# A change to a kernel

A Trainium2 kernel in raw Bass. Each change is traced through the code before it is run; then its result is given, and at the end why.

## The inputs

The reference program's inputs, by name, type and shape:

~~~text
x: float32 [3125, 256]
src: int32 [100000]
dst: int32 [100000]
edge_attr_128: float32 [100000, 128]
edge_weight: float32 [100000]
edge_weight_n2: float32 [100000]
L0_gnn_W1: float32 [256, 256]
L0_gnn_W2: float32 [256, 256]
L1_gnn_Wn: float32 [256, 256]
L1_gnn_bn: float32 [256]
L1_gnn_We: float32 [256, 128]
L1_gnn_be: float32 [256]
L1_gnn_attn: float32 [1, 1, 256]
L2_gnn_gamma: float32 [256]
L2_gnn_beta: float32 [256]
L2_gnn_W_in: float32 [256, 256]
L2_gnn_b_in: float32 [256]
L2_gnn_W_out: float32 [256, 256]
L2_gnn_b_out: float32 [256]
L2_gnn_W_x2i: float32 [512, 512]
L2_gnn_b_x2i: float32 [512]
L2_gnn_W_h2h: float32 [256, 512]
L3_gnn_W_conv: float32 [256, 128]
L3_gnn_b_conv: float32 [128]
L3_gnn_W_lin: float32 [128, 64]
L3_gnn_b_lin: float32 [64]
L3_gnn_W_dec1: float32 [64, 128]
L3_gnn_b_dec1: float32 [128]
L3_gnn_W_dec2: float32 [128, 256]
L3_gnn_b_dec2: float32 [256]
~~~

## The kernel

This version passes the check below. Parts that the changes do not touch are left out, as marked.

~~~python
import concourse.bass as bass
from concourse import mybir
from contextlib import ExitStack
fp32 = mybir.dt.float32
bf16 = mybir.dt.bfloat16
i32 = mybir.dt.int32
fp32r = mybir.dt.float32r
ALU = mybir.AluOpType
ACT = mybir.ActivationFunctionType
AX = mybir.AxisListType
ds = bass.ds
N = 3125
E = 100000
D = 256
DE = 128
P = 125
# ... lines 17 to 25 left out
S = 128
# ... lines 27 to 60 left out
    def sem(self, j):
        return self.sems[j % len(self.sems)]
# ... lines 63 to 70 left out
    def __init__(self, eng, sem, start=0):
        self.eng, self.sem, self.start, self.n = eng, sem, start, 0
# ... lines 73 to 85 left out
    def sem(self, name):
        self.sems.append(self.ctx.enter_context(self.nc.semaphore(f"{self.tag}_{name}")))
        return self.sems[-1]
# ... lines 89 to 165 left out
C = 8
GP = E // (C * P)
def phase_count(nc, k, src, dst, w_in, w_out, we, be, attn, A, B, X):
    ctx = ExitStack()
    with ctx:
        a = Scope(nc, ctx, "cnt")
        f = k["front"]
        flat = (lambda t: t[0:GP, :, :].rearrange("g b n -> g (b n)"))
# ... lines 174 to 176 left out
        dbr, sbr = a.sb("dbr", [GP, C * P], bf16), a.sb("sbr", [GP, C * P], bf16)
        raws, rawd = a.sb("raws", [GP, C * P], i32), a.sb("rawd", [GP, C * P], i32)
# ... lines 179 to 183 left out
        we_sb, bec = a.sb("we_sb", [128, 2, DE]), a.sb("bec", [128, 2])
# ... lines 185 to 189 left out
        turns, least, mine = a.sb("turns", [1, 1]), a.sb("least", [GP, 1]), a.sb("mine", [GP, NB])
# ... lines 191 to 205 left out
        with nc.Block() as block:
            @block.sync
            def _(sp):
                sp.dma_start(rawd[:, :], dst.rearrange("(g n) -> g n", g=GP)).then_inc(raw_in, 16)
                sp.dma_start(raws[:, :], src.rearrange("(g n) -> g n", g=GP)).then_inc(raw_in, 16)
                sp.dma_start(win, w_in.rearrange("(g n) -> g n", g=GP)).then_inc(rest_in, 16)
                sp.dma_start(wout, w_out.rearrange("(g n) -> g n", g=GP)).then_inc(rest_in, 16)
# ... lines 213 to 256 left out
            def _(dve):
# ... lines 258 to 271 left out
                for t, (blk, bf) in enumerate((("dblk", dbf), ("sblk", sbf))):
                    dve.wait_ge(turned, t + 1)
                    plane = pT[0:P, 8 * t:8 * t + 8, 0:GP].rearrange("p j g -> p g j")
# ... lines 275 to 277 left out
                for q in range(5):
                    if q >= 2:
                        dve.wait_ge(counted, q - 1)
                    v.tensor_tensor(ohd[:, q % 2, :, :], dbf[:, Q * q:Q * q + Q].unsqueeze(2).to_broadcast([P, Q, NB]),
                                    f["io25"][0:P, :].unsqueeze(1).to_broadcast([P, Q, NB]), ALU.is_equal)
# ... lines 283 to 285 left out
                    if q == 0:
                        chain(v.tensor_reduce(least[:, :], dblkg, AX.X, ALU.min))
                        v.tensor_scalar(mine[:, :], f["io25"][0:GP, :], least[:, :], f["gp1"][0:GP, :], ALU.is_ge, ALU.mult
# ... lines 289 to 294 left out
                chain(v.tensor_reduce(f["last"][:, :], pF[0:NB, 0:GP], AX.X, ALU.max))
                chain(v.tensor_scalar(f["last"][:, :], f["last"][:, :], 1.0, 2.0, ALU.max, ALU.add))
                dve.wait_ge(vdone, 1)
                chain(v.tensor_copy(f["vrow"][:, :], pV[0:P, 0:DE]))
# ... lines 299 to 313 left out
                chain(v.tensor_tensor_scan(inc[:, :], one25[:, :], most[:, :], 0.0, ALU.mult, ALU.add))
                chain(v.tensor_tensor(first[:, :], inc[:, :], most[:, :], ALU.subtract))
                dve.wait_ge(prefixed, 1)
                chain(v.tensor_copy(k["group_start"][0:1, 0:NB + 1], pK[0:1, 128:128 + NB + 1]))
                chain(v.tensor_scalar(turns[:, :], pK[0:1, 128 + NB:129 + NB], (RING + 1) / 2.0, 1.0 / RING, ALU.add, ALU.mult))
                chain(v.tensor_scalar(turns[:, :], turns[:, :], MAGIC, None, ALU.add))
                chain(v.tensor_scalar(k["group_start"][0:1, 30:31], turns[:, :], -MAGIC, None, ALU.add))
                chain(v.tensor_scalar(k["group_start"][0:1, 29:30], turns[:, :], -MAGIC, -1.0, ALU.add, ALU.add))
                chain(v.tensor_scalar(spare[:, 0:1], pK[0:1, 128 + NB:129 + NB], 2.0, FILL // 2 + 2.0 * RING + 2 - FILL * FILLS, ALU.mult, ALU.add))
                chain(v.tensor_scalar(spare[:, 0:1], spare[:, 0:1], 1.0 / FILL, MAGIC, ALU.mult, ALU.add))
                chain(v.tensor_scalar(k["group_start"][0:1, 31:32], spare[:, 0:1], -MAGIC, 1.0, ALU.add, ALU.max))
                dve.sem_inc(started, 1)
                chain(v.tensor_copy(g0[:, :], pK[0:NB, 256:257]))
                chain(v.scalar_tensor_tensor(first[:, :], g0[:, :].to_broadcast([NB, HALF]), 2.0, first[:, :], ALU.mult, ALU.add))
                chain(v.tensor_scalar(f["base"][:, :].rearrange("d (f j) -> d f j", f=HALF),
                                      first[:, :].unsqueeze(2).to_broadcast([NB, HALF, HALF]), float(L), -float(L * MID), ALU.mult, ALU.add))
                fifth, sblk = f["fifth"], f["sblk"]
                chain(v.tensor_scalar(fifth[:, :], sblk, -float(HALF // 2), 1.0 / HALF, ALU.add, ALU.mult))
                chain(v.tensor_scalar(fifth[:, :], fifth[:, :], MAGIC, None, ALU.add))
                chain(v.tensor_scalar(fifth[:, :], fifth[:, :], -MAGIC, -float(HALF), ALU.add, ALU.mult))
                chain(v.tensor_tensor(fifth[:, :], fifth[:, :], sblk, ALU.add))
                chain(v.tensor_scalar(fifth[:, :], fifth[:, :], P / 2.0 * NCA + HALF * MID, None, ALU.add))
            @block.scalar
            def _(act):
                for t, (rows, plane) in enumerate(((dbr, dblkg), (sbr, sblkg))):
                    act.wait_ge(split, t + 1)
                    nc.scalar.copy(rows[:, :].rearrange("g (j p) -> g j p", j=C), by_node(plane)).then_inc(rowed, 1)
                for t, field in ((2, DST), (3, SRC), (4, WIN), (5, WOUT)):
                    act.wait_ge(turned, t + 1)
                    s = 8 * (t % 2)
                    nc.scalar.copy(stage[:, :, field].rearrange("p (g j) -> p g j", j=C),
                                   pT[0:P, s:s + 8, 0:GP].rearrange("p j g -> p g j")).then_inc(fields_out, 1)
            @block.tensor
            def _(pe):
                t_ = nc.tensor
                pe.wait_ge(consts, CONSTS)
                for t, plane in enumerate(planes):
                    if t < 2:
                        pe.wait_ge(split, t + 1)
                    elif t < 4:
                        pe.wait_ge(moded, t - 1)
                    else:
                        pe.wait_ge(rest_in, 5 * 16)
                    if t >= 2:
                        pe.wait_ge(blocks_out if t < 4 else fields_out, t % 2 + 1)
                    for j in range(C):
                        ins = t_.transpose(pT[0:P, 8 * (t % 2) + j, 0:GP], by_node(plane)[:, j, :], k["ident"][0:GP, 0:GP])
                    ins.then_inc(turned, 1)
                pe.wait_ge(mined, 1)
                t_.transpose(pF[0:NB, 0:GP], mine[:, :], k["ident"][0:GP, 0:GP]).then_inc(flipped, 1)
                pe.wait_ge(spread, 1)
                for t in range(2):
                    t_.matmul(pV[0:P, 0:DE], attnb[:, t, :], we_sb[:, t, :], start=(t == 0), stop=(t == 1))
                for t in range(2):
                    ins = t_.matmul(pV[0:P, 256:257], attnb[:, t, :], bec[:, t:t + 1], start=(t == 0), stop=(t == 1))
                ins.then_inc(vdone, 1)
                for q in range(5):
                    pe.wait_ge(hot, q + 1)
                    if q == 0:
                        t_.matmul(pM[0:P, 0:P], k["zeros_bf"][0:P, 0:P], k["zeros_bf"][0:P, 0:P], start=True, stop=False,
                                  skip_group_check=True)
                    for c in range(0, Q, 5):
                        ins = t_.matmul(pM[0:P, 0:P], ohd[:, q % 2, c:c + 5, :].rearrange("p c b -> p (c b)"),
                                        ohs[:, q % 2, :, c:c + 5].rearrange("p b c -> p c b"), start=False,
                                        stop=(q == 4 and c + 5 == Q), skip_group_check=True)
                    ins.then_inc(counted, 1)
                pe.wait_ge(m5ed, 1)
                for j in range(5):
                    ins = t_.matmul(pK[0:NB, 0:NB], k["ident"][0:P, NB * j:NB * j + NB], m5[:, NB * j:NB * j + NB],
                                    start=(j == 0), stop=(j == 4))
                ins.then_inc(summed, 1)
                pe.wait_ge(grouped, 1)
                t_.matmul(pK[0:1, 128:128 + NB + 1], f["grp"][:, :], ptri[:, 0:NB + 1], start=True, stop=True)
                t_.matmul(pK[0:NB, 256:257], ptri[:, 0:NB], f["grp"][:, :], start=True, stop=True).then_inc(prefixed, 1)
        clear_semaphores(nc, a)
UNROLL, SLOT, KINDS = 8, 4, 3
def phase_front(nc, k, edge_attr, A, X):
    ctx = ExitStack()
    with ctx:
        b = Scope(nc, ctx, "put")
# ... lines 394 to 400 stand in the diff
        planes = b.sb("planes", [2 * NB, 2, CP], bf16)
        mine, theirs = b.sb("mine", [K, 2, C, P], bf16), b.sb("theirs", [K, 2, C + 1, W2], bf16)
        io50, col = b.sb("io50", [K, 1]), b.sb("col", [K, 6])
        ohd, ohs = b.sb("ohd", [P, 4, C, NB], bf16), b.sb("ohs", [P, 4, C, NB], bf16)
        eye, minus = b.sb("eye", [NB, NB], bf16), b.sb("minus", [NB, NB], bf16)
        hit = b.sb("hit", [P, C, 2 * NB])
        pos, order, dot = (b.sb(n, [P, 4, C]) for n in ("pos", "order", "dot"))
        spot, chk = b.sb("spot", [P, 2 * C]), b.sb("chk", [P, 2 * C])
        index = b.sb("index", [P, EC], i32)
        words_in, hot = b.sb("words_in", [L, UNROLL, HALF, F]), b.sb("hot", [L, SLOT, 2, HALF * S], bf16)
        hot_of = hot[:, :, :, :].rearrange("l r t (c n) -> l r t c n", n=S)
        left_in, left_out = b.sb("left_in", [L, HALF, S]), b.sb("left_out", [L, HALF, S])
        right_in, right_out = b.sb("right_in", [L, HALF, P]), b.sb("right_out", [L, HALF, P])
        T = b.sb("T", [L, 2, KINDS * HALF, P])
        rows5, part, pick5, floor5 = b.sb("rows5", [P, HALF, P]), b.sb("part", [P, P]), b.sb("pick5", [P, NB]), b.sb("floor5", [P, 1])
        deg, root = b.sb("deg", [P, NB]), b.sb("root", [P, NB])
        ended = b.sb("ended", [NB, 1])
        acc, begun, starts = (af[0:NB, 1600 + 1000 * q:1600 + 1000 * q + w] for q, w in enumerate((NUA, NUA, NB * HALF + 1)))
        row_at, rq = (af[0:1, 4400 + 1000 * q:4400 + 1000 * q + NUA] for q in range(2))
        ps = b.ps("ps", [128, 4096])
        pC = [ps[0:NB, 512 * h:512 * h + NB * (C + 1)] for h in range(2)]
        pL = [ps[0:P, 1024 + 1024 * t:2048 + 1024 * t].rearrange("p (c n) -> p c n", c=C // 2) for t in range(2)]
        pR, pN = (ps[:, 1024 * q:1024 * q + 1024].rearrange("p (h n) -> p h n", h=2) for q in range(2))
        pS, pH = ps[:, 3072:3584], ps[:, 0:512]
        blocks_in, loaded = [b.sem(f"blocks_in{h}") for h in range(2)], [b.sem(f"loaded{h}") for h in range(2)]
# ... lines 426 to 432 stand in the diff
            b.sem(n) for n in ("rooted", "listed", "rowed", "needed", "begun_at", "tabled", "list_chain", "tallied", "shifted"))
        hots, cast, kept, rights, outs, moved, passed = (
            b.sem(n) for n in ("hots", "cast", "kept", "rights", "outs", "moved", "passed"))
        counted_in, summed_in, summed_out = (b.sem(n) for n in ("counted_in", "summed_in", "summed_out"))
        fetched = [b.sem(f"fetched{r}") for r in range(UNROLL)]
        saved = [b.sem(f"saved{r}") for r in range(SLOT)]
        stored = [b.sem(f"stored{r}") for r in range(2)]
        slots = k["slots"].rearrange("l c f -> (l c) f")
        AHEAD = 2
        HEAD = 8
        TURNS = GP // 4
        def blocks(eng, step):
            def bound(b):
                return eng.value_load(k["block_start"][0:1, ds(b, 1)], min_val=0, max_val=NU)
            def some(i, n):
                u0, u1 = bound(2 * HALF * i), bound(2 * HALF * i + 1)
                for m in range(n):
                    b = 2 * HALF * i + m
                    last = isinstance(b, int) and b == NB * HALF - 1
                    u0, u1 = u1, step(b, m, i, u0, u1, lambda: None if last else bound(b + 2) if m + 1 < n else None)
            with eng.Fori(0, NB // 2) as i:
                some(i, 2 * HALF)
            some(NB // 2, HALF)
        with nc.Block() as block:
            @block.sync
            def _(sp):
                ea_v = edge_attr.rearrange("(g p j) k -> g p (j k)", p=P, j=C)
                with sp.Fori(0, TURNS) as i:
                    for u in range(4):
                        g, h = 4 * i + u, u % 2
                        sp.wait_ge(rows_hot, g - 1 + HEAD)
                        for t, plane in enumerate((k["dblk_rows"], k["sblk_rows"])):
                            sp.dma_start(planes[NB * t:NB * t + NB, h, :], plane[ds(g, 1), :].to_broadcast([NB, CP])
                                         ).then_inc(blocks_in[h], 16)
                        sp.wait_ge(dotted, g - 1 + HEAD)
                        for rows_of in EVEN:
                            sp.dma_start(ea[rows_of, h, :, :].rearrange("p c k -> p (c k)"),
                                         ea_v[ds(g, 1), rows_of, :].rearrange("o p n -> (o p) n")).then_inc(loaded[h], 16)
                def fetch(u, r):
                    need = sp.value_load(f["need_at"][0:1, ds(u, 1)], min_val=3, max_val=GP + 2)
                    sp.wait_ge(progress, need)
                    sp.dma_start(words_in[:, r, :, :], k["slots"][:, ds(HALF * u, HALF), :]).then_inc(fetched[r], 16)
                sp.wait_ge(tabled, 1)
                for sem in saved:
                    sp.sem_inc(sem, 32)
                for u in range(AHEAD):
                    fetch(u, u)
                turns = turns_of(sp, k)
                with sp.Fori(0, turns) as i:
                    for j in range(UNROLL):
                        u = UNROLL * i + j
                        sp.wait_ge(kept, u + 1)
                        fetch(u + AHEAD, (j + AHEAD) % UNROLL)
                        sp.wait_ge(hots, u + 1)
                        for t in (SRC, DST):
                            sp.dma_start(k["hot"][t][ds(u, 1)].rearrange("o p n -> (o p) n"), hot[:, j % SLOT, t, :]
                                         ).then_inc(saved[j % SLOT], 16)
                turns = turns_of(sp, k)
                for j in range(SLOT):
                    sp.wait_ge(saved[j], 64 * turns + 32)
                for j in range(AHEAD):
                    sp.wait_ge(fetched[j], 16 * turns + 16)
                sp.sem_inc(passed, 1)
                sp.wait_ge(tallied, 1)
                for q in range(HALF):
                    sp.dma_start(rows5[NB * q:NB * q + NB, :, :].rearrange("p t n -> p (t n)"),
                                 k["counts"][:, P, q * PB * P:(q + 1) * PB * P]).then_inc(tallied, 16)
            @block.vector
            def _(dve):
                v = nc.vector
                def row_hots(i, u):
                    g, h = 4 * i + u, u % 2
                    dve.wait_ge(blocks_in[h], 32 * (2 * i + u // 2) + 32)
                    dve.wait_ge(looked, 2 * g - 2 + HEAD)
                    v.tensor_scalar(mine[0:2 * NB, h, :, :].rearrange("b c n -> b (c n)"), planes[:, h, :], io50[0:2 * NB, :],
                                    None, ALU.is_equal)
                    v.tensor_scalar(theirs[0:2 * NB, h, 0:C, 0:P], planes[:, h, :].rearrange("b (c n) -> b c n", c=C),
                                    io50[0:2 * NB, :], 256.0, ALU.is_equal, ALU.mult).then_inc(rows_hot, 1)
                def column_hots(i, u):
                    g = 4 * i + u
                    dve.wait_ge(counted, g - 3 + HEAD)
                    for hots_of, blk in ((ohd, dblk), (ohs, sblk)):
                        ins = v.tensor_tensor(hots_of[:, u, :, :], blk[:, ds(g * C, C)].unsqueeze(2).to_broadcast([P, C, NB]),
                                              io25[0:P, :].unsqueeze(1).to_broadcast([P, C, NB]), ALU.is_equal)
                    ins.then_inc(cols_hot, 1)
                def edge_dot(i, u):
# ... lines 519 to 528 stand in the diff
                        half = slice(C // 2 * t, C // 2 * t + C // 2)
                        dve.wait_ge(looked, 2 * g + t + 1 + HEAD)
                        v.tensor_tensor(hit[:, half, :].rearrange("p c (t s) -> p c t s", t=2),
                                        pL[t][:, :, P:W2].rearrange("p c (t s) -> p c t s", t=2),
                                        ohs[:, u, half, :].unsqueeze(2).to_broadcast([P, C // 2, 2, NB]), ALU.mult
                                        ).then_inc(picked, 1)
                    dve.wait_ge(picked, 2 * g + 2 + HEAD)
                    chain(v.tensor_reduce(pos[:, u, :], hit[:, :, :], AX.X, ALU.add))
                def place(chain, i, u):
                    g = 4 * i + u
                    both = (lambda t: t[:, u:u + 2, :].rearrange("p h c -> p (h c)"))
                    dve.wait_ge(ranked, 2 * g + 4 + HEAD)
                    chain(v.scalar_tensor_tensor(spot[:, :], both(order), 0.5, both(pos), ALU.mult, ALU.add))
                    chain(v.tensor_scalar(chk[:, :], spot[:, :], (P - L + 1) / 2.0, 1.0 / L, ALU.add, ALU.mult))
                    chain(v.tensor_scalar(chk[:, :], chk[:, :], MAGIC, None, ALU.add))
                    chain(v.tensor_scalar(chk[:, :], chk[:, :], -MAGIC, None, ALU.add))
                    chain(v.scalar_tensor_tensor(spot[:, :], chk[:, :], -float(L), spot[:, :], ALU.mult, ALU.add))
                    chain(v.scalar_tensor_tensor(chk[:, :], chk[:, :], float(HALF), f["fifth"][:, ds(g * C, 2 * C)], ALU.mult, ALU.add))
                    v.scalar_tensor_tensor(index[:, ds(g * C, 2 * C)], spot[:, :], float(NCA), chk[:, :], ALU.mult, ALU.add
                                           ).then_inc(placed, 2)
                def turn(chain, i, first, last):
                    for u in range(4):
                        row_hots(i, u)
                        if not (last and u >= 2):
                            column_hots(i + (u + 2) // 4, (u + 2) % 4)
                        edge_dot(i, u)
                        if not (first and u == 0):
                            pick(chain, i - (u == 0), (u - 1) % 4)
                        if u == 1 and not first:
                            place(chain, i - 1, 2)
                        if u == 3:
                            place(chain, i, 0)
                for sem in (rows_hot, cols_hot, dotted, picked, placed):
                    dve.sem_inc(sem, HEAD)
                chain = Chain(dve, dve_chain)
                chain(v.memset(theirs[:, :, :, :], 0.0))
                chain(v.tensor_scalar(io50[:, :], iop[0:K, :], float(NB), -float(NB), ALU.is_ge, ALU.mult))
                chain(v.tensor_tensor(io50[:, :], io50[:, :], iop[0:K, :], ALU.add))
                for t in range(3):
                    chain(v.tensor_scalar(col[:, t:t + 1], iop[0:K, :], float(2 * NB + t), None, ALU.is_equal))
                chain(v.tensor_tensor(col[:, 3:4], col[:, 1:2], col[:, 2:3], ALU.add))
                chain(v.scalar_tensor_tensor(col[:, 4:5], col[:, 2:3], -512.0, col[:, 0:1], ALU.mult, ALU.add))
                chain(v.scalar_tensor_tensor(col[:, 4:5], col[:, 1:2], -0.5, col[:, 4:5], ALU.mult, ALU.add))
                chain(v.tensor_scalar(col[:, 5:6], col[:, 1:2], -1.0, None, ALU.mult))
                steps = k["iota"][0:K, :].unsqueeze(1).to_broadcast([K, C, P])
                for h in range(2):
                    chain(v.tensor_scalar(mine[:, h, :, :], steps, col[:, 0:1], col[:, 3:4], ALU.mult, ALU.add))
                    chain(v.tensor_scalar(theirs[:, h, 0:C, 0:P], steps, col[:, 5:6], col[:, 4:5], ALU.mult, ALU.add))
                chain(v.tensor_copy(theirs[0:NB, 1, C, P:P + NB], f["base"][:, :]))
                chain(v.tensor_tensor(theirs[0:NB, 1, C, P + NB:W2], f["base"][:, :], theirs[0:NB, 1, C, P:P + NB], ALU.subtract))
                chain(v.tensor_copy(eye[:, :], k["ident"][0:NB, 0:NB]))
                chain(v.tensor_scalar(minus[:, :], k["ident"][0:NB, 0:NB], -1.0, None, ALU.mult))
                dve.sem_inc(based, 1)
                column_hots(0, 0)
                column_hots(0, 1)
                turn(chain, 0, True, False)
                start, chain = chain.n, Chain(dve, dve_chain, 0)
                PER = 4 + 2 * 6
                with dve.Fori(1, TURNS - 1) as i:
                    chain = Chain(dve, dve_chain, PER * i + (start - PER))
                    turn(chain, i, False, False)
                    assert chain.n == PER, chain.n
                chain = Chain(dve, dve_chain, start + PER * (TURNS - 2))
# ... lines 592 to 597 stand in the diff
                for q in range(1, HALF):
                    chain(v.scalar_tensor_tensor(acc, iou[0:NB, :], first[:, q:q + 1], acc, ALU.is_ge, ALU.add))
                dve.sem_inc(listed, 1)
                chain(v.tensor_scalar(ended[:, :], iop[0:NB, :], float(NB - 1), 2.0 * NUA, ALU.is_ge, ALU.mult))
                chain(v.scalar_tensor_tensor(ended[:, :], f["grp"][:, :], 2.0, ended[:, :], ALU.mult, ALU.add))
                chain(v.tensor_tensor(ended[:, :], ended[:, :], first[:, 0:1], ALU.add))
                chain(v.tensor_scalar(begun, iou[0:NB, :], ended[:, :], None, ALU.is_ge))
                chain(v.scalar_tensor_tensor(begun, iou[0:NB, :], first[:, 0:1], begun, ALU.is_ge, ALU.subtract))
                dve.sem_inc(needed, 1)
                chain(v.tensor_tensor(starts[:, 0:NB * HALF].rearrange("d (e f) -> d e f", f=HALF),
                                      first[:, :].unsqueeze(1).to_broadcast([NB, NB, HALF]),
                                      k["ident"][0:NB, 0:NB].unsqueeze(2).to_broadcast([NB, NB, HALF]), ALU.mult))
                chain(v.tensor_scalar(starts[:, NB * HALF:NB * HALF + 1], f["grp"][:, :], 2.0, None, ALU.mult))
                dve.sem_inc(begun_at, 1)
                chain(v.memset(hot[:, :, :, :], 0.0))
                chain(v.memset(hot_of[:, :, :, :, P:P + 1], 1.0))
                chain(v.tensor_scalar(floor5[:, :], iop[0:P, :], -float(NB // 2), 1.0 / NB, ALU.add, ALU.mult))
                chain(v.tensor_scalar(floor5[:, :], floor5[:, :], MAGIC, None, ALU.add))
                chain(v.tensor_scalar(floor5[:, :], floor5[:, :], -MAGIC, -float(NB), ALU.add, ALU.mult))
                chain(v.tensor_tensor(floor5[:, :], floor5[:, :], iop[0:P, :], ALU.add))
                chain(v.tensor_scalar(pick5[:, :], io25[0:P, :], floor5[:, :], None, ALU.is_equal))
                w = NUA // 2
                dve.wait_ge(rowed, 2)
                for h in range(2):
                    chain(v.tensor_scalar(row_at[:, h * w:(h + 1) * w], pR[0:1, h, 0:w], -1.0, None, ALU.add))
                chain(v.tensor_scalar(rq, row_at, -float(HALF // 2), 1.0 / HALF, ALU.add, ALU.mult))
                chain(v.tensor_scalar(rq, rq, MAGIC, None, ALU.add))
                chain(v.tensor_scalar(rq, rq, -MAGIC, None, ALU.add))
                chain(v.scalar_tensor_tensor(row_at, rq, -float(HALF), row_at, ALU.mult, ALU.add))
                chain(v.tensor_scalar(k["tile_at"][:, :], row_at, float(HALF * TS), None, ALU.mult))
                chain(v.tensor_scalar(k["parts_at"][:, :], row_at, float(3 * HALF), None, ALU.mult))
                dve.wait_ge(rowed, 5)
                for h in range(2):
                    chain(v.tensor_copy(f["need_at"][:, h * w:(h + 1) * w], pN[0:1, h, 0:w]))
                chain(v.tensor_copy(k["block_start"][0:1, 0:NB * HALF + 1], pS[0:1, 0:NB * HALF + 1]))
                for sem, head in ((outs, SLOT), (tabled, 1)):
                    dve.sem_inc(sem, head)
                with dve.Fori(0, turns_of(dve, k)) as i:
                    for j in range(UNROLL):
                        u, h = UNROLL * i + j, j % SLOT
                        field = (lambda t: words_in[:, j, :, t].unsqueeze(2).to_broadcast([L, HALF, P]))
                        dve.wait_ge(fetched[j], 16 * i + 16)
                        dve.wait_ge(saved[h], 64 * i + 32 * (j // SLOT) + 32)
                        dve.wait_ge(counted_in, u + 1)
                        dve.wait_ge(cast, u + 1)
                        dve.wait_ge(outs, u + 1)
                        for t in (SRC, DST):
                            for c in range(HALF):
                                ins = v.tensor_scalar(hot[:, h, t, c * S:c * S + P], k["iota_bf"][:, :], words_in[:, j, c, t:t + 1],
                                                      None, ALU.is_equal)
                        ins.then_inc(hots, 1)
                        dve.wait_ge(hots, u + 1)
                        dve.wait_ge(summed_in, u + 1)
                        v.tensor_tensor(right_in[:, :, :], hot_of[:, h, DST, :, 0:P], field(WIN), ALU.mult).then_inc(rights, 1)
                        dve.wait_ge(summed_out, u + 1)
                        v.tensor_copy(left_out[:, :, :], hot_of[:, h, DST, :, :])
                        v.tensor_tensor(right_out[:, :, :], hot_of[:, h, SRC, :, 0:P], field(WOUT), ALU.mult).then_inc(outs, 1)
                dve.wait_ge(tallied, 81)
                v.tensor_reduce(part[:, :], rows5[:, :, :].rearrange("p t n -> p n t"), AX.X, ALU.add).then_inc(tallied, 1)
                dve.wait_ge(tallied, 83)
                v.tensor_scalar(deg[:, :], pH[0:P, 0:NB], 1.0, None, ALU.add).then_inc(shifted, 1)
                dve.wait_ge(rooted, 1)
                v.reciprocal(k["dinv"][:, :], root[:, :]).then_inc(rooted, 1)
                dve.wait_ge(rooted, 2)
            @block.scalar
            def _(act):
                def high(i, u):
                    g, h = 4 * i + u, u % 2
                    act.wait_ge(counted, g + 1 + HEAD)
                    act.wait_ge(looked, 2 * g - 2 + HEAD)
                    nc.scalar.copy(theirs[0:NB, h, :, P:P + NB], pC[h].rearrange("b (c s) -> b c s", s=NB)).then_inc(highs, 1)
                def low(i, u):
                    g, h = 4 * i + u, u % 2
                    act.wait_ge(negated, g + 1 + HEAD)
                    nc.scalar.copy(theirs[0:NB, h, :, P + NB:W2], pC[h].rearrange("b (c s) -> b c s", s=NB)).then_inc(lows, 1)
                def rank(i, u, t):
                    g = 4 * i + u
                    act.wait_ge(picked, 2 * g + t + 1 + HEAD)
                    act.wait_ge(placed, g - 3 - u % 2 + HEAD)
                    for c in range(C // 2):
                        ins = nc.scalar.activation(pL[t][:, c, 0:P], pL[t][:, c, 0:P], ACT.Sign,
                                                   accum_out=order[:, u, C // 2 * t + c:C // 2 * t + c + 1])
                    ins.then_inc(ranked, 1)
# ... lines 681 to 686 stand in the diff
                    for u in range(4):
                        high(i, u)
                        if not (first and u < 2):
                            rank(i - (u < 2), (u - 2) % 4, 1)
                            put_logit(i - (u < 2), (u - 2) % 4)
# ... lines 692 to 698 stand in the diff
                    turn(i, False)
                rank(TURNS - 1, 2, 1)
                put_logit(TURNS - 1, 2)
                rank(TURNS - 1, 3, 0)
                rank(TURNS - 1, 3, 1)
                put_logit(TURNS - 1, 3)
                def widen(u):
                    act.wait_ge(hots, u + 1)
                    act.wait_ge(summed_in, u + 1)
                    nc.scalar.copy(left_in[:, :, :].rearrange("p c n -> p (c n)"),
                                   hot[:, ds(u % SLOT, 1), SRC, :].rearrange("p a n -> p (a n)")).then_inc(cast, 1)
                    nc.scalar.copy(k["words"][:, ds(HALF * u, HALF), :],
                                   words_in[:, ds(u % UNROLL, 1), :, :].rearrange("p a c (t f) -> p (a c) t f", f=4)[:, :, :, 0]
                                   ).then_inc(kept, 1)
                def evacuate(b, n, i, u1):
                    h, d, q = n % 2, b // HALF if isinstance(b, int) else 2 * i + n // HALF, n % HALF
                    act.wait_ge(summed_out, u1 + 1)
                    act.wait_ge(stored[h], 32 * (HALF * i + n // 2) + 32)
                    nc.scalar.copy(k["outd"][:, ds(d, 1), q * PB:(q + 1) * PB].rearrange("p a n -> p (a n)"),
                                   ps[0:P, 2048 * h:2048 * h + HALF * TS].rearrange("p (t q) -> p t q", q=TS)[:, :, P])
                    nc.scalar.copy(T[:, h, :, :], ps[:, 2048 * h:2048 * h + KINDS * HALF * TS].rearrange("p (t q) -> p t q", q=TS)[:, :, 0:P]
                                   ).then_inc(moved, 1)
                def store(b, n, i):
                    h, d, q = n % 2, b // HALF if isinstance(b, int) else 2 * i + n // HALF, n % HALF
                    act.wait_ge(moved, b + 1 + 2)
                    act.dma_start(k["counts"][ds(d, 1), :, q * PB * P:(q + 1) * PB * P].rearrange("o p n -> (o p) n"),
                                  T[:, h, 0:HALF, :].rearrange("p s q -> p (s q)")).then_inc(stored[h], 16)
                    act.dma_start(k["pair"][ds(d, 1), :, :, q * PB * P:(q + 1) * PB * P].rearrange("o t p n -> p (o t) n"),
                                  T[:, h, HALF:KINDS * HALF, :].rearrange("p (t s) q -> p t (s q)", t=2)).then_inc(stored[h], 16)
                act.wait_ge(tabled, 1)
                for sem, head in ((stored[0], 32), (stored[1], 32), (cast, SLOT), (moved, 2), (kept, UNROLL - AHEAD)):
                    act.sem_inc(sem, head)
                def step(b, n, i, u0, u1, following):
                    last = isinstance(b, int) and b == NB * HALF - 1
                    with act.Fori(u0 + 1, u1 if last else u1 + 1) as u:
                        widen(u)
                    u2 = following()
                    if n > 0:
                        store(b - 1, n - 1, i)
                    evacuate(b, n, i, u1)
                    if n == 2 * HALF - 1 or last:
                        store(b, n, i)
                    return u2
                widen(0)
                blocks(act, step)
                act.drain().then_inc(cast, 2 * UNROLL)
                act.drain().then_inc(kept, 2 * UNROLL)
                for h, blocks_of_h in enumerate((NB * HALF - NB * HALF // 2, NB * HALF // 2)):
                    act.wait_ge(stored[h], 32 + 32 * blocks_of_h)
                act.sem_inc(tallied, 1)
                act.wait_ge(shifted, 1)
                nc.scalar.activation(root[:, :], deg[:, :], ACT.Sqrt).then_inc(rooted, 1)
            @block.tensor
            def _(pe):
                t_ = nc.tensor
                def carry(i, u):
                    g, h = 4 * i + u, u % 2
                    pe.wait_ge(lows, g + HEAD)
                    pe.sem_inc(carried, 1)
                    for t in range(2):
                        part = theirs[0:NB, 1 - h, C, P + NB * t:P + NB * t + NB]
                        ins = t_.matmul(pC[h], eye[:, :], part.unsqueeze(1).to_broadcast([NB, C + 1, NB]), start=False, stop=False,
                                        skip_group_check=True)
                    ins.then_inc(counted, 1)
                def count(i, u):
                    g, h = 4 * i + u, u % 2
                    pe.wait_ge(lows, g - 1 + HEAD)
                    pe.wait_ge(cols_hot, g + 1 + HEAD)
                    t_.matmul(pC[h][:, 0:1], k["zeros_bf"][0:P, 0:NB], k["zeros_bf"][0:P, 0:1], start=True, stop=False,
                              skip_group_check=True)
                    for c in range(C):
                        t_.matmul(pC[h][:, NB * (c + 1):NB * (C + 1)], ohd[:, u, c, :],
                                  ohs[:, u, c, :].unsqueeze(1).to_broadcast([P, C - c, NB]), start=False, stop=False,
                                  skip_group_check=True)
                def negate(i, u):
                    g, h = 4 * i + u, u % 2
                    pe.wait_ge(highs, g + 1 + HEAD)
                    pe.sem_inc(carried, 1)
                    t_.matmul(pC[h], minus[:, :], theirs[0:NB, h, :, P:P + NB], start=False, stop=False,
                              skip_group_check=True).then_inc(negated, 1)
                def look(i, u):
                    g, h = 4 * i + u, u % 2
                    pe.wait_ge(rows_hot, g + 1 + HEAD)
                    pe.wait_ge(lows, g + 1 + HEAD)
                    for t in range(2):
                        pe.wait_ge(ranked, 2 * g - 1 + t + HEAD)
# ... lines 785 to 796 left out
                for sem in (counted, negated, looked):
                    pe.sem_inc(sem, HEAD)
# ... lines 799 to 848 left out
            def _(pool):
                for g in range(GP):
                    i, h = g // 2, g % 2
                    pool.wait_ge(placed, 2 * (g // 2) + 2 + HEAD)
                    pool.wait_ge(staged, g + 1 + HEAD)
# ... lines 854 to 860 left out
                for h in range(2):
                    pool.wait_ge(sent[h], 16 * C * (GP // 2))
                    pool.sem_inc(progress, 1)
        clear_semaphores(nc, b)
def phase_heavy(nc, k):
    ctx = ExitStack()
    with ctx:
        s = Scope(nc, ctx, "hvy")
        degree, flag, before = (s.sb(n, [P, NB]) for n in ("degree", "flag", "before"))
# ... lines 870 to 874 left out
        with nc.Block() as block:
# ... lines 876 to 884 left out
            def _(dve):
# ... lines 886 to 894 left out
                v.tensor_tensor(chosen[:, :, :], k["iota"][0:P, 0:HEAVY].unsqueeze(1).to_broadcast([P, NB, HEAVY]),
                                k["rank"][:, :].unsqueeze(2).to_broadcast([P, NB, HEAVY]), ALU.is_equal).then_inc(picked, 1)
# ... lines 897 to 908 left out
def phase_logits(nc, k, logit, negated, scratch):
    ctx = ExitStack()
    with ctx:
# ... lines 912 to 933 left out
        with nc.Block() as block:
# ... lines 935 to 1068 left out
            def _(act):
# ... lines 1070 to 1073 left out
                with act.Fori(0, turns_of(act, k)) as i:
                    for j in range(RING):
# ... lines 1076 to 1079 left out
                        for c in range(G):
                            ins = nc.scalar.activation(raised[:, j % 2, c * P:(c + 1) * P], hot[:, j, c * S:c * S + P], ACT.Copy,
# ... lines 1082 to 1136 left out
        self.sem, self.head = scope.sem(name), head
# ... lines 1138 to 1294 left out
def phase_conv(nc, k, tag, H, width, chained, make_row, make_tail):
    ctx = ExitStack()
    with ctx:
# ... lines 1298 to 1318 left out
        with nc.Block() as block:
# ... lines 1320 to 1362 left out
            def _(act):
# ... lines 1364 to 1368 left out
                for b in range(NB):
                    act.wait_ge(topped, b + 1)
                    nc.scalar.activation(halves[:, b, 0:width], tmp[:, b % 2, :], ACT.Copy, scale=k["keep"][:, b:b + 1]
# ... lines 1372 to 1421 left out
def phase_decode(nc, k, H, X, scratch, a, out):
    ctx = ExitStack()
    with ctx:
# ... lines 1425 to 1442 left out
        used, scaled, relued, lined, z_ready, decoded, d_ready, multiplied, added = (
            s.sem(n) for n in ("used", "scaled", "relued", "lined", "z_ready", "decoded", "d_ready", "multiplied", "added"))
# ... lines 1445 to 1448 left out
        with nc.Block() as block:
# ... lines 1450 to 1461 left out
            def _(pe):
                t_ = nc.tensor
                def tail(i, q):
# ... lines 1465 to 1475 left out
                    if q >= 2:
                        pe.wait_ge(d_ready, i + 1)
                        for m in range(2 * q - 4, min(2 * q - 2, len(sets[i]))):
                            n = SET * i + m
                            if n >= 2:
                                pe.wait_ge(added, n - 1)
# ... lines 1482 to 1506 left out
            def _(act):
# ... lines 1508 to 1510 left out
                act.dma_start(bl[:, :], a["L3_gnn_b_lin"].unsqueeze(1)).then_inc(ready, 16)
                act.dma_start(b1[:, :], a["L3_gnn_b_dec1"].unsqueeze(1)).then_inc(ready, 16)
                act.dma_start(bc[:, :], a["L3_gnn_b_conv"].unsqueeze(1)).then_inc(ready, 16)
# ... lines 1514 to 1538 left out
            def _(dve):
# ... lines 1540 to 1548 left out
                def final(i):
                    group, h = sets[i], i % 2
                    for m, d in enumerate(group):
                        n = SET * i + m
                        dve.wait_ge(multiplied, n + 1)
                        v.tensor_tensor(r[:, m, :], pl[0:P, n % 2, 0:D], b2[:, :], ALU.add).then_inc(added, 1)
                        dve.wait_ge(added, n + 1)
# ... lines 1556 to 1587 left out
def phase_weighted(nc, k, tag, by_dst, H, width, weight, make, attention=None, scratch=None):
    ctx = ExitStack()
    with ctx:
# ... lines 1591 to 1601 left out
        multiplied, added = (None, None) if by_dst else (s.steps("multiplied", 2, pairs), s.steps("added", 2, pairs))
# ... lines 1603 to 1625 left out
        with nc.Block() as block:
# ... lines 1627 to 1630 left out
            def _(pe):
                t_ = nc.tensor
                def multiply(d, h, after_last):
# ... lines 1634 to 1642 left out
                    for r in range(pairs):
                        if r == 1:
                            pe.wait_ge(last_moved, after_last)
                        if not isinstance(d, int) or d + r // 2 > 0:
                            added.freed(pe, d, r)
# ... lines 1648 to 1651 left out
                def step(d, h, n):
# ... lines 1653 to 1655 left out
                    if n == 2 and not by_dst:
                        added.freed(pe, d - 1, 1)
# ... lines 1658 to 1710 left out
            def _(dve):
                v = nc.vector
                def add(d):
                    for r in range(pairs):
                        out = hooks["sum"][:, 2 * r:min(2 * r + 2, NB), :].rearrange("p b n -> p (b n)")
                        multiplied.after(dve, d, r)
                        v.tensor_tensor(out, out, product(r, out.shape[-1]), ALU.add).then_inc(added.sem(r), 1)
# ... lines 1718 to 1734 left out
                def step(d, h, n):
# ... lines 1736 to 1747 left out
                    if n > 0:
                        if n == 2:
                            for f in range(2):
                                added.freed(dve, d - 1, f)
# ... lines 1752 to 1764 left out
                else:
                    for f in range(2):
                        added.freed(dve, NB - 1, f)
# ... lines 1768 to 1864 left out
def phase_batch_norm(nc, k, X, Hn, Q, gamma, beta):
    PART = NB // 5
    ctx = ExitStack()
    with ctx:
# ... lines 1869 to 1875 left out
        with nc.Block() as block:
# ... lines 1877 to 1903 left out
            def _(dve):
                v = nc.vector
                chain = Chain(dve, chain_sem)
                wide = (lambda t: t[:, :].unsqueeze(1).to_broadcast([P, PART, D]))
# ... lines 1908 to 1921 left out
def phase_gates(nc, k, X, a_in, a_out, Hn, w_x2i, b_x2i, w_h2h, w_conv, out):
    KC = D // 128
    ctx = ExitStack()
    with ctx:
        s = Scope(nc, ctx, "upd")
        xt, yt = s.sb("xt", [128, 2, KC, P]), s.sb("yt", [128, 2, 2, P])
        w, wc = s.sb("w", [128, 3 * KC, 2 * D]), s.sb("wc", [128, 2, DE])
# ... lines 1929 to 1940 left out
        with nc.Block() as block:
# ... lines 1942 to 1956 left out
            def _(pe):
# ... lines 1958 to 1980 left out
                def multiply_y(d):
# ... lines 1982 to 1984 left out
                    for t in range(2):
                        ins = t_.matmul(po[0:P, d % 2, 0:DE], yt[:, d % 2, t, :], wc[:, t, :], start=(t == 0), stop=(t == 1))
# ... lines 1987 to 2026 left out
            def _(dve):
# ... lines 2028 to 2057 left out
                def scale_y(d):
                    dve.wait_ge(y_multiplied, d + 1)
                    v.tensor_scalar(out[:, d, 0:DE], po[0:P, d % 2, 0:DE], k["dinv"][:, d:d + 1], None, ALU.mult).then_inc(y_scaled, 1)
# ... lines 2061 to 2074 left out
def build_program(nc, a, out):
    ctx = ExitStack()
    with ctx:
# ... lines 2078 to 2082 left out
        k = {
# ... lines 2084 to 2089 left out
            "dblk_rows": nc.dram_tensor("dblk_rows", [GP, C * P], bf16).ap(),
            "sblk_rows": nc.dram_tensor("sblk_rows", [GP, C * P], bf16).ap(),
# ... lines 2092 to 2116 left out
        def with_logit(dve, chain, d, po, tiles):
            chain(v.tensor_tensor(row(A, d)[:, 0:D], po[:, 0:D], tiles["bn"][:, :], ALU.add))
            chain(v.scalar_tensor_tensor(po[:, 0:D], row(A, d)[:, 0:D], 1.0, tiles["attn"][:, :], ALU.mult, ALU.mult,
                                         accum_out=k["hs"][:, ds(d, 1)]))
        with ExitStack() as sorted_edges:
# ... lines 2122 to 2127 left out
            with ExitStack() as fronts:
                f = Scope(nc, fronts, "ord")
                k["outd"] = f.sb("outd", [P, NB, NB])
                k["front"] = {"dblk": columns(0), "sblk": columns(1),
# ... lines 2132 to 2136 left out
                              "vrow": f.sb("vrow", [P, DE]), "becol": f.sb("becol", [P, 1])}
# ... lines 2138 to 2183 left out
~~~

## The check

Each version is built for the chip and then run in the instruction-level simulator with its race detector on. The run must end, and the outputs must be finite and agree with the reference within bounds. A version can fail by a data race, a semaphore race, a deadlock, NaN or inf, wrong values, a read of memory that it has not written, or a refusal by the build. The simulator fills memory that was never written with NaN and refuses most reads of bytes that still belong to an earlier tile.

## Change 1, to the kernel above

~~~diff
--- before.py
+++ after.py
@@ -394,7 +394,8 @@
         f = k["front"]
         stage, dblk, sblk, io25, iop = f["stage"], f["dblk"], f["sblk"], f["io25"], f["iop"]
         af = A[:, :, :].rearrange("p b n -> p (b n)")
-        ea, prod = (af[:, 1600 + 2048 * q:3648 + 2048 * q].rearrange("p (h c n) -> p h c n", h=2, c=C) for q in range(2))
+        ea = af[:, 1600:3648].rearrange("p (h c n) -> p h c n", h=2, c=C)
+        prod = af[:, 3648:5696].rearrange("p (h c n) -> p h c n", h=4, c=C // 2)
         K = 2 * NB + 3
         CP = C * P
         W2 = P + 2 * NB
@@ -426,7 +427,7 @@
         based, cols_hot, rows_hot, dotted, picked, placed = (
             b.sem(n) for n in ("based", "cols_hot", "rows_hot", "dotted", "picked", "placed"))
         counted, carried, negated, looked = (b.sem(n) for n in ("counted", "carried", "negated", "looked"))
-        highs, lows, ranked, staged = (b.sem(n) for n in ("highs", "lows", "ranked", "staged"))
+        highs, lows, ranked, staged, added = (b.sem(n) for n in ("highs", "lows", "ranked", "staged", "added"))
         sent = k["sent"]
         dve_chain, progress = b.sem("dve_chain"), b.sem("progress")
         rooted, listed, rowed, needed, begun_at, tabled, list_chain, tallied, shifted = (
@@ -519,10 +520,11 @@
                     g, h = 4 * i + u, u % 2
                     dve.wait_ge(loaded[h], 32 * (2 * i + u // 2) + 32)
                     dve.wait_ge(staged, g - 3 + HEAD)
-                    for c in range(C):
-                        ins = v.tensor_tensor_reduce(prod[:, h, c, :], ea[:, h, c, :], f["vrow"][:, :], 1.0, 0.0, ALU.mult, ALU.add,
-                                                     dot[:, u, c:c + 1])
-                    ins.then_inc(dotted, 1)
+                    for c in range(C // 2):
+                        v.tensor_tensor_reduce(ea[:, h, c, :], ea[:, h, c, :], f["vrow"][:, :], 1.0, 0.0, ALU.mult, ALU.add,
+                                               dot[:, u, c:c + 1])
+                    v.tensor_tensor(prod[:, u, :, :], ea[:, h, C // 2:C, :], f["vrow"][:, :].unsqueeze(1).to_broadcast([P, C // 2, DE]), ALU.mult
+                                    ).then_inc(dotted, 1)
                 def pick(chain, i, u):
                     g = 4 * i + u
                     for t in range(2):
@@ -592,6 +594,7 @@
                 turn(chain, TURNS - 1, False, True)
                 pick(chain, TURNS - 1, 3)
                 place(chain, TURNS - 1, 2)
+                dve.wait_ge(staged, GP + HEAD)
                 chain = Chain(dve, list_chain)
                 iou, first = f["iou"], f["first"]
                 chain(v.tensor_scalar(acc, iou[0:NB, :], first[:, 0:1], None, ALU.is_ge))
@@ -681,6 +684,10 @@
                 def put_logit(i, u):
                     g = 4 * i + u
                     act.wait_ge(dotted, g + 1 + HEAD)
+                    for c in range(C // 2):
+                        ins = nc.scalar.activation(prod[:, u, c, :], prod[:, u, c, :], ACT.Copy, accum_out=dot[:, u, C // 2 + c:C // 2 + c + 1])
+                    ins.then_inc(added, 1)
+                    act.wait_ge(added, g + 1 + HEAD)
                     nc.scalar.activation(stage[:, ds(g * C, C), EDGE], dot[:, u, :], ACT.Identity, bias=f["becol"][:, :]
                                          ).then_inc(staged, 1)
                 def turn(i, first):
@@ -692,7 +699,7 @@
                         low(i, u)
                         if not (first and u < 1):
                             rank(i - (u < 1), (u - 1) % 4, 0)
-                for sem in (highs, lows, ranked, staged):
+                for sem in (highs, lows, ranked, staged, added):
                     act.sem_inc(sem, HEAD)
                 turn(0, True)
                 with act.Fori(1, TURNS) as i:
~~~

### Trace

1. Diff, in order.
 - Views: `ea` keeps af columns 1600:3648 as [h=2, c=8, n]. `prod` keeps 3648:5696 but becomes [h=4, c=4, n].
 - Semaphores: a new `added` in scope b.
 - `edge_dot`: four `tensor_tensor_reduce` calls in place on `ea[:, h, 0:4, :]` into `dot[:, u, 0:4]`, then one `tensor_tensor` into `prod[:, u]` that increments `dotted`.
 - Vector tail: new `dve.wait_ge(staged, GP + HEAD)` before the list chain.
 - `put_logit`: four in-place ACT.Copy activations on `prod[:, u, c, :]` with `accum_out` to `dot[:, u, 4:8]`; the last increments `added`, then a wait on `added`.
 - `added` joins the scalar HEAD increments.

2. Shapes. 5696 - 3648 = 2048, and 2048 / (4·4) = 128 = DE. For `ea`, 2048 / (2·8) = 128. The tensor_tensor output `prod[:, u, :, :]` is [rows, 4, 128]; its first input `ea[:, h, 4:8, :]` is the same; its second is `vrow` [125, 128], unsqueezed and broadcast to [125, 4, 128]. The old code paired `ea` and `prod` rows with `vrow` rows, so the partition counts agree. All are SBUF operands starting at the same partition, legal for VectorE. No new SBUF is taken.

3. Dtype. Could a narrow A spoil the sums? `ea` is filled by `sp.dma_start` from `edge_attr`, and the Trainium skill says a casting DMA belongs to the GpSimd queue only, so `ea` has edge_attr's own dtype, and `prod` shares it. `dot` is created with the scope's default dtype, as before. The halves now reach `dot` by two engines, both computing in fp32; only rounding order can move.

4. In-place write of `ea`. Output and first input are the identical access pattern, so each element replaces itself; no shifted overlap arises. Channels 4:8, read by the tensor_tensor, are disjoint from the written 0:4. Can the next DMA land on a late in-place write? The load for g waits `dotted >= g - 1 + HEAD`. For g = 2 that is 9, reached after group 0's tensor_tensor. The four reduces sit ahead of it on VectorE, a strict FIFO queue, and the old loop also counted only its last instruction. At g = 99 the wait is 106, meaning groups 0 to 98 are done; group 97, the previous holder of h = 1, is included. The load side is held by `loaded[h] >= 32 * (2i + u//2) + 32`, unchanged.

5. `prod` slot reuse, now four deep and shared by two engines. DVE writes slot u at g after `staged >= g - 3 + HEAD`.
 - g = 0..3: thresholds 5 to 8, met by the HEAD increment of 8; the slots are new.
 - g = 4, slot 0: threshold 9, meaning group 0's Identity has finished. That Identity follows `act.wait_ge(added, 9)`, met after group 0's last Copy; so reads and writes of slot 0 are over.
 - g = 50, slot 2: threshold 55, so groups 0 to 46 are staged; group 46 was slot 2's holder.
 - g = 99, slot 3: threshold 104, so group 95 is staged.
 The old two-deep indexing by h would have collided with a reader three groups behind; the new index is u, and the wait distance of four fits it.

6. Scalar side of one group. `act.wait_ge(dotted, g + 1 + HEAD)`: for g = 0 it needs 9, so `prod[:, 0]` and `dot[:, 0, 0:4]` are written. The four Copies write `dot[:, 0, 4]` to `dot[:, 0, 7]`. Does Identity read those before they land? Step 5's wait is on the semaphore attached to the last Copy, and the three before it are ahead in FIFO order. It is the same form that `rank` uses for `order`, whose reader waits on `ranked`. All eight columns have a writer before the read, so no unwritten byte enters `stage`.

7. Could `accum_out` add onto an old `dot` value? The activation accumulator sums the results along the free dimension. `rank` writes `order` by `accum_out` with no printed clearing, and its values must be right on each of 25 turns, so the destination is overwritten. Copy with default scale and bias leaves the product as is. The Trainium skill puts copy in every table set as filler, so no absent function arises.

8. `dot` reuse. DVE writes columns 0:4 at g + 4 behind the `staged` wait of step 5. ACT writes 4:8 at g + 4 only after `dotted >= g + 5 + HEAD`, itself after that wait, hence after Identity of g.

9. Counting `added`. HEAD = 8 is given on the scalar queue before `turn(0, True)`. Each `put_logit` adds one; group g waits for g + 9 after its own increment: 9 for g = 0, 59 for g = 50, 108 for g = 99. At the wait the only increments possible are those of groups 0..g, all from this queue, so no other increment can satisfy it. `b.sem` registers it with the scope that `clear_semaphores(nc, b)` receives. About 55 semaphores are in this scope by the printed names; one more is small beside the 256 on the core, of which some are reserved.

10. The tail. `starts` begins at 3600, so it crosses 3648 and overlaps `prod`; `row_at` at 4400 and `rq` at 5400 do so too. Previously `prod` was touched by DVE only; now ACT may still be on group 99. Is that closed? `dve.wait_ge(staged, GP + HEAD)` needs 108: 8 + 100, reached only by group 99's Identity, after its Copies. The wait stands before the first list write. `acc` and `begun` overlap `ea`, whose last DVE writes precede `dotted` 108, which precedes `staged` 108, so they are complete as well.

11. Can the tail wait hang? ACT's last items are rank(2,1), put_logit 98, rank(3,0), rank(3,1), put_logit 99. Rank of group 99 needs `picked` 200 + HEAD, given by `pick(chain, TURNS - 1, 3)`, and `placed >= 95 + HEAD`, given by earlier places. Put_logit needs `dotted` 108. All stand ahead of the DVE wait, so 108 arrives.

12. Cycle inside the loop. `edge_dot(g)` needs put_logit(g - 4), which follows rank(g - 4, 1), which needs pick(g - 4); DVE issues that right after edge_dot(g - 3). At g = 4: pick(0) comes after edge_dot(1). The new self-wait on `added` needs nothing from another engine. The scalar turn's order of high, rank, put_logit, low is unaltered, and `chain` counts stay at PER = 16, since no chained call was added.

13. Weighing. Several lines of the phase are left out, such as the remaining pool code, but nothing printed there touches `prod`, `dot` or `added`. The riskiest new access is ACT's use of `prod` against DVE's later list writes on the same columns; `dve.wait_ge(staged, GP + HEAD)` closes it, and `staged >= g - 3 + HEAD` closes the slot reuse. The residual doubt is a builder rule on Copy with `accum_out`. The forecast is that the version passes.

Verdict before the run: it passes the check (chance of passing: 86 in 100).

### Result

The version passed the check. It also gave the right result on a Trainium2 chip.

## Why change 1 passed

A near version failed with a data race:

~~~text
RaceCondition: Single-core race (core 0)
WRITE(all_A) without proper synchronization with prior op WRITE(all_A) which is Activation instruction #1502, but this WRITE is only synchronized with Activation instructions through #1501.
Prior Instruction I-2278 : ACT Activation wait:S[put_dotted]>=108 out=[dt.float32@all_A_set+5184:[[6425, 125], [1, 128]], dt.float32@put_dot_set+28:[[32, 125], [1, 1]]] in=[dt.float32@all_A_set+5184:[[6425, 125], [1, 128]], 0, 1, 0] func=ActivationFunctionType.Copy 
[cut]
~~~

From that version to this one:

~~~diff
--- before.py
+++ after.py
@@ -595,4 +595,5 @@
                 pick(chain, TURNS - 1, 3)
                 place(chain, TURNS - 1, 2)
+                dve.wait_ge(staged, GP + HEAD)
                 chain = Chain(dve, list_chain)
                 iou, first = f["iou"], f["first"]
~~~

The weakest place is the end of the vector stream. In the four-deep `prod`, `put_logit` now makes ACT write in place to columns that the list chain reuses: `starts` from 3600, `row_at` from 4400, `rq` from 5400. `dve.wait_ge(staged, GP + HEAD)` keeps it right: 100 + 8 = 108 is reached only by group 99's Identity, which follows `act.wait_ge(added, g + 1 + HEAD)`, hence all its Copies.

The near version lacks only that line. Its message names ACT's Copy with `put_dotted`>=108, so g = 99. Output offset 5184 is 3648 + 3·512, slot 3, channel 0, and `dot` offset 28 is 3·8 + 4, the first Copy. The later write is synchronized with ACT only through #1501, likely the last Sign of `rank(TURNS - 1, 3, 1)`, since `place` waits for `ranked` 2·98 + 4 + 8 = 208. `ranked` says nothing of the Copies behind it.

The message cuts off the later writer. It is likely a write of `row_at`, if `NUA` exceeds 784, and `NUA` is not printed: `starts` ends near column 3726 and `rq` begins past 5312. The deciding rule, that two engines' writes to the same bytes need a semaphore path, comes from the message. The near version on a chip: not run.

The trace in hindsight. The forecast was right. Step 10 decided it: it found the list buffers on top of `prod` and closed them with the `staged` wait that the near version lacks.

Step 4 is false in "meaning groups 0 to 98 are done": 106 - 8 = 98 groups, so 0 to 97; group 97 is still included. Step 5 is false in "a reader three groups behind": indexing by `h` repeats every two groups, so the clash would be with the reader two behind. Neither changes the verdict.

Step 7's reading of `accum_out` was an inference from `rank`; the pass and the correct chip result support it, and also settle step 13's doubt about Copy with `accum_out`. Step 13 noted left-out pool code.

To carry over. When work on a buffer moves from one engine to another, look for later phases of the first engine that reuse the same columns under other names, and check that a wait there covers the new engine's last instruction, not just an earlier one such as the ranking.
